# Attention stage: softmax sum and DVE's reciprocal moved into PSUM, with scores, exponentials and value matmuls split into half-steps

A Trainium2 kernel in raw Bass, reviewed for correctness before it was run.

## The reference

~~~python
import numpy as np
import jax
import jax.numpy as jnp
def _softmax(x, axis=-1):
    return jax.nn.softmax(x, axis=axis)
def _gelu(x):
    return jax.nn.gelu(x, approximate=True)
def _silu(x):
    return jax.nn.silu(x)
def _sigmoid(x):
    return jax.nn.sigmoid(x)
def _layernorm(x, axis=-1, eps=1e-05):
    m = jnp.mean(x, axis=axis, keepdims=True)
    v = jnp.var(x, axis=axis, keepdims=True)
    return (x - m) / jnp.sqrt(v + eps)
def _scatter_add(tgt, idx, src, axis=0):
    return tgt.at[idx].add(src)
def _segment_sum(src, seg, n):
    return jax.ops.segment_sum(src, seg, n)
kernel_name = 'mk_flamingo_gated_d1_seqx_r4_3ae2ac'
def setup_inputs(seed: int=0):
    np.random.seed(seed)
    _w = jnp.asarray
    def _rec_inputs():
        import jax
        import jax.numpy as jnp
        _rk = jax.random.key(seed)
        x = -0.0002928 + 1 * jax.random.normal(jax.random.fold_in(_rk, 1), (8, 512, 256), jnp.float32)
        _lenS = 512 - jax.random.randint(jax.random.fold_in(_rk, 7), (8,), 0, max(1, 512 // 4) + 1, jnp.int32)
        _lenS2 = 512 - jax.random.randint(jax.random.fold_in(_rk, 8), (8,), 0, max(1, 512 // 4) + 1, jnp.int32)
        _ctx_1024P = jax.random.normal(jax.random.fold_in(_rk, 11), (8, 16, 256), jnp.float32)
        _ctx_1024c = jax.random.dirichlet(jax.random.fold_in(_rk, 511), 0.3 * jnp.ones((16,), jnp.float32), (8, 512))
        _ctx_1024t = jnp.einsum('bsk,bkd->bsd', _ctx_1024c, _ctx_1024P)
        _ctx_1024t = _ctx_1024t * jax.lax.rsqrt(jnp.mean(jnp.square(_ctx_1024t)) + 1e-12) * 0.953939
        ctx_1024 = -1.39393e-06 + 0.999914 * (_ctx_1024t + 0.3 * jax.random.normal(jax.random.fold_in(_rk, 611), (8, 512, 256), jnp.float32))
        _g = jax.random.normal(jax.random.fold_in(_rk, 9001), (2, 1), jnp.float32)
        _g = jnp.sign(_g) * jnp.maximum(jnp.abs(_g), 1.0) + (_g == 0) * 1.0
        g_xattn = _g[0]
        g_ffn = _g[1]
        return (x, ctx_1024, g_xattn, g_ffn)
    x, ctx_1024, g_xattn, g_ffn = _rec_inputs()
    def _L0_xattn_setup():
        import jax, jax.numpy as jnp
        import numpy as np
        B, S, D, H = (2, 512, 256, 16)
        DK = D // H
        key = jax.random.key(seed)
        ks = jax.random.split(key, 11)
        s = 1.0 / np.sqrt(D)
        w = lambda k: jax.random.normal(k, (D, D), jnp.float32) * s
        b = lambda k: jax.random.normal(k, (D,), jnp.float32) * s
        return {'query': jax.random.normal(ks[0], (B, S, D), jnp.float32), 'key': jax.random.normal(ks[1], (B, S, D), jnp.float32), 'value': jax.random.normal(ks[2], (B, S, D), jnp.float32), 'Wq': w(ks[3]), 'bq': b(ks[4]), 'Wk': w(ks[5]), 'bk': b(ks[6]), 'Wv': w(ks[7]), 'bv': b(ks[8]), 'Wo': w(ks[9]), 'bo': b(ks[10])}
    _L0_xattn_all = _L0_xattn_setup()
    _L0_xattn_in = {k: v for k, v in _L0_xattn_all.items() if k in ('Wq', 'bq', 'Wk', 'bk', 'Wv', 'bv', 'Wo', 'bo')}
    del _L0_xattn_all
    def _L0_ffn_setup():
        import jax, jax.numpy as jnp
        import numpy as np
        QMAX = 127.0
        def _ste_round(v):
            return v + jax.lax.stop_gradient(jnp.round(v) - v)
        def _act_fake_quant(x, clip_factor):
            scale = jax.nn.sigmoid(clip_factor) * jnp.max(jnp.abs(x)) / QMAX
            return jnp.clip(_ste_round(x / scale), -QMAX - 1.0, QMAX) * scale
        def _weight_fake_quant(w):
            scale = jnp.max(jnp.abs(w), axis=1, keepdims=True) / QMAX
            return jnp.clip(_ste_round(w / scale), -QMAX - 1.0, QMAX) * scale
        key = jax.random.key(seed)
        k1, k2, k3, k4 = jax.random.split(key, 4)
        B, S, H, I = (8, 2048, 256, 704)
        return {'x': jax.random.normal(k1, (B, S, H), dtype=jnp.float32), 'clip_x': jnp.full((1,), 4.0, dtype=jnp.float32), 'clip_down': jnp.full((1,), 4.0, dtype=jnp.float32), 'w_gate': jax.random.normal(k2, (I, H), dtype=jnp.float32) * 0.02, 'w_up': jax.random.normal(k3, (I, H), dtype=jnp.float32) * 0.02, 'w_down': jax.random.normal(k4, (H, I), dtype=jnp.float32) * 0.02}
    _L0_ffn_all = _L0_ffn_setup()
    _L0_ffn_in = {k: v for k, v in _L0_ffn_all.items() if k in ('clip_x', 'clip_down', 'w_gate', 'w_up', 'w_down')}
    del _L0_ffn_all
    return {'x': x, 'ctx_1024': ctx_1024, 'g_xattn': g_xattn, 'g_ffn': g_ffn, 'L0_xattn_Wq': _L0_xattn_in['Wq'], 'L0_xattn_bq': _L0_xattn_in['bq'], 'L0_xattn_Wk': _L0_xattn_in['Wk'], 'L0_xattn_bk': _L0_xattn_in['bk'], 'L0_xattn_Wv': _L0_xattn_in['Wv'], 'L0_xattn_bv': _L0_xattn_in['bv'], 'L0_xattn_Wo': _L0_xattn_in['Wo'], 'L0_xattn_bo': _L0_xattn_in['bo'], 'L0_ffn_clip_x': _L0_ffn_in['clip_x'], 'L0_ffn_clip_down': _L0_ffn_in['clip_down'], 'L0_ffn_w_gate': _L0_ffn_in['w_gate'], 'L0_ffn_w_up': _L0_ffn_in['w_up'], 'L0_ffn_w_down': _L0_ffn_in['w_down']}
def reference(x, ctx_1024, g_xattn, g_ffn, L0_xattn_Wq, L0_xattn_bq, L0_xattn_Wk, L0_xattn_bk, L0_xattn_Wv, L0_xattn_bv, L0_xattn_Wo, L0_xattn_bo, L0_ffn_clip_x, L0_ffn_clip_down, L0_ffn_w_gate, L0_ffn_w_up, L0_ffn_w_down):
    import jax
    import jax.numpy as jnp
    def _L0_xattn_ref(query, key, value, Wq, bq, Wk, bk, Wv, bv, Wo, bo):
        import jax, jax.numpy as jnp
        import numpy as np
        B, S, D, H = (2, 512, 256, 16)
        DK = D // H
        Bq, Sq, _ = query.shape
        Sk = key.shape[1]
        q = (query @ Wq + bq).reshape(Bq, Sq, H, DK)
        k = (key @ Wk + bk).reshape(Bq, Sk, H, DK)
        v = (value @ Wv + bv).reshape(Bq, Sk, H, DK)
        scores = jnp.einsum('bqhd,bkhd->hbqk', q, k) / np.sqrt(DK)
        attn = jax.nn.softmax(scores.reshape(H * Bq, Sq, Sk), axis=0).reshape(H, Bq, Sq, Sk)
        out = jnp.einsum('hbqk,bkhd->bqhd', attn, v).reshape(Bq, Sq, H * DK)
        return out @ Wo + bo
    def _L0_ffn_ref(x, clip_x, clip_down, w_gate, w_up, w_down):
        import jax, jax.numpy as jnp
        import numpy as np
        QMAX = 127.0
        def _ste_round(v):
            return v + jax.lax.stop_gradient(jnp.round(v) - v)
        def _act_fake_quant(x, clip_factor):
            scale = jax.nn.sigmoid(clip_factor) * jnp.max(jnp.abs(x)) / QMAX
            return jnp.clip(_ste_round(x / scale), -QMAX - 1.0, QMAX) * scale
        def _weight_fake_quant(w):
            scale = jnp.max(jnp.abs(w), axis=1, keepdims=True) / QMAX
            return jnp.clip(_ste_round(w / scale), -QMAX - 1.0, QMAX) * scale
        xq = _act_fake_quant(x, clip_x[0])
        gate = jnp.einsum('bsh,ih->bsi', xq, _weight_fake_quant(w_gate))
        up = jnp.einsum('bsh,ih->bsi', xq, _weight_fake_quant(w_up))
        h = _act_fake_quant(jax.nn.silu(gate) * up, clip_down[0])
        return jnp.einsum('bsi,hi->bsh', h, _weight_fake_quant(w_down))
    x = x + jnp.tanh(g_xattn[0]) * _L0_xattn_ref(_layernorm(x, axis=-1), ctx_1024, ctx_1024, L0_xattn_Wq, L0_xattn_bq, L0_xattn_Wk, L0_xattn_bk, L0_xattn_Wv, L0_xattn_bv, L0_xattn_Wo, L0_xattn_bo)
    x = x + jnp.tanh(g_ffn[0]) * _L0_ffn_ref(_layernorm(x, axis=-1), L0_ffn_clip_x, L0_ffn_clip_down, L0_ffn_w_gate, L0_ffn_w_up, L0_ffn_w_down)
    return x
_drawn_inputs = setup_inputs
def setup_inputs(seed=0):
    import zlib
    import numpy as np
    out = dict(_drawn_inputs(seed))
    spreads = {}
    factors = {'L0_ffn_w_gate': 4.686, 'L0_ffn_w_up': 4.669, 'L0_ffn_w_down': 4.595}
    for name, (base, spread) in spreads.items():
        noise = np.random.default_rng([zlib.crc32(name.encode()), seed]).standard_normal(out[name].shape)
        drawn = base * np.exp(spread * noise) if base else spread * noise
        out[name] = jnp.asarray(drawn.astype(out[name].dtype))
    for name, factor in factors.items():
        out[name] = (out[name] * factor).astype(out[name].dtype)
    return out
~~~

## The kernel before

This version passed the check below.

Parts that the change does not touch are left out, as marked.

~~~python
from contextlib import ExitStack
import concourse.bass as bass
from concourse import mybir
F32 = mybir.dt.float32
BF16 = mybir.dt.bfloat16
ALU = mybir.AluOpType
ACT = mybir.ActivationFunctionType
AX = mybir.AxisListType
RMAX = bass.bass_isa.ReduceOp.max
P = 128
B, S, D, H = 8, 512, 256, 16
DK = D // H
NC = S // P
DC = D // P
CT = B * P
BANK = 512
I = 704
IC = (I + P - 1) // P
IL = I - (IC - 1) * P
EPS = 1e-5
QMAX = 127.0
MAGIC = 12582912.0
LOWEST = -3.0e38
K_PARTS = (0, 0, 1, 1, 0, 2, 1, 2)
Q_PARTS = (0, 1, 0, 1, 2, 0, 2, 1)
def bcast_rows(vec, n):
    return vec.rearrange("(a n) -> a n", a=1).to_broadcast([P, n])
def add_identity(pool, tile, value, done):
    pool.memset(tile, 0.0).then_inc(done, 1)
    pool.wait_ge(done, 1)
    pool.affine_select(out=tile, in_=tile, compare_op=ALU.not_equal, fill=value, base=0,
                       pattern=[[-1, P]], channel_multiplier=1).then_inc(done, 1)
class Chain:
    def __init__(self, eng, sem):
        self.eng, self.sem, self.n = eng, sem, 0
    def __call__(self, ins):
        self.n += 1
        ins.then_inc(self.sem, 1)
        self.eng.wait_ge(self.sem, self.n)
KRING = 4
NT = NC * B
TB = 4
def prepare(nc, sem, x, ctx_in, wq, bq, wk, bk, wv, bv, wg, wu, wd, k_stack, q_stack, keep):
# ... lines 44 to 46 left out
    UB, GB = 3, 3
    with ExitStack() as es:
        def sb(name, shape, dt=F32):
            return es.enter_context(nc.sbuf_tensor(name, shape, dt))
# ... lines 51 to 78 left out
        psT = es.enter_context(nc.psum_tensor("psT", [P, 2, BANK], F32))
        psP = es.enter_context(nc.psum_tensor("psP", [P, 4, BANK], F32))
        psV = es.enter_context(nc.psum_tensor("psV", [P, 2, BANK], F32))
# ... lines 82 to 89 left out
        TR = 2 * DC * 2
        UN = 8
        units = [(m, dc, n) for m in range(2) for dc in range(DC) for n in range(2)]
        with nc.Block() as block:
            @block.sync
            def _(sp):
# ... lines 96 to 101 left out
                for dst, src in ((bk_s, bk), (bq_s, bq)):
                    sp.dma_start(dst[:], src.rearrange("(c p) -> p c", p=P), allow_slow_non_contiguous=True).then_inc(s["w_loaded"], 16)
                sp.dma_start(bv_s[:], bcast_rows(bv, D)).then_inc(s["w_loaded"], 16)
                load(1)
# ... lines 106 to 110 left out
                for c in range(NC):
# ... lines 112 to 114 left out
                    for g in range(2 * DC):
# ... lines 116 to 121 left out
                        for r, part in enumerate(plan):
                            sp.dma_start(stack[c, h0:h0 + H // DC, r * DK:(r + 1) * DK, :],
                                         parts[:, u % GB, part, :]).then_inc(stacked[u % GB], 16)
                for i in range(GB):
                    sp.wait_ge(stacked[i], 16 * 8 * len(range(i, NC * 2 * DC, GB)))
# ... lines 127 to 139 left out
            def _(pe):
                def turn(src, c, first):
                    for w in range(TR // 2):
                        k = first + w
# ... lines 144 to 280 left out
            def _(dve):
                step = Chain(dve, s["chain"])
                def variance(c):
# ... lines 284 to 290 left out
                    step(last)
                    nc.vector.tensor_scalar(ve[:], mv[:, :, 1], EPS, None, ALU.add).then_inc(s["var_ready"], 1)
                def normalise(c):
                    xc = xb[:, c % 2]
# ... lines 295 to 312 left out
                def store_v(c):
                    for b2 in range(B // 2):
# ... lines 315 to 319 left out
                        for j in range(2):
                            last = nc.vector.tensor_tensor(
                                vpad[:, c, 2 * b2 + j, :].rearrange("p (r e d) -> p r e d", e=3, d=DK)[:, :, 0:3:2, :],
                                psV[:, v % 2, j * D:(j + 1) * D].rearrange("p (r e d) -> p r e d", e=2, d=DK),
                                bv_s[:].rearrange("p (r e d) -> p r e d", e=2, d=DK), ALU.add)
                        last.then_inc(s["v_stored"], 1)
                def weight_steps():
# ... lines 327 to 334 left out
                    for src, _, at, rows, n in regions:
                        last = nc.vector.tensor_reduce(w_max[0:rows, at:at + n], src, AX.X, ALU.max,
                                                       apply_absolute_value=True)
                        yield
                    wstep(last)
                    wstep(nc.vector.tensor_scalar(w_scale[:], w_max[:], 1.0 / QMAX, None, ALU.mult))
                    wstep(nc.vector.reciprocal(w_inv[:], w_scale[:]))
                    for src, _, at, rows, n in regions:
                        for j in range(n):
                            last = nc.vector.tensor_scalar(src[:, j, :], src[:, j, :], w_inv[0:rows, at + j:at + j + 1],
                                                           MAGIC, ALU.mult, ALU.add)
                        yield
                    wstep(last)
# ... lines 348 to 358 left out
                for c in range(NC):
                    for i in range(UN):
# ... lines 361 to 370 left out
                        if u == 3:
                            copy_x(0)
                        if i == 1 and c + 1 < NC:
                            variance(c + 1)
                        if i == 3 and c + 1 < NC:
                            normalise(c + 1)
                        if c >= 1:
# ... lines 378 to 383 left out
def maxima(nc, sem, k_stack, q_stack, keep):
    shift = keep["shift"]
    LANES = 2
    UNITS = B // LANES * NC
    BUFS = 4
    RING = 4
    DIRECT = NC - 1
    PER = NC - 1
    with ExitStack() as es:
        k_head = es.enter_context(nc.sbuf_tensor("k_head", [P, 2, NC, CT], BF16))
        q_head = es.enter_context(nc.sbuf_tensor("q_head", [P, 2, NC, CT], BF16))
        copies = es.enter_context(nc.sbuf_tensor("copies", [P, RING, LANES * S], BF16))
        high = es.enter_context(nc.sbuf_tensor("high", [P, NC, LANES * S], BF16))
        ps = es.enter_context(nc.psum_tensor("ps_max", [P, BUFS, LANES * S], F32))
        loaded = [sem(f"head_loaded{i}") for i in range(2)]
        scored, copied, updated, high_set, folded = (
            sem(n) for n in ("max_scored", "max_copied", "max_updated", "high_set", "max_folded"))
        def copy_number(u):
            return (u // NC) * PER + u % NC
        def update_of(n):
            return (n // PER) * NC + n % PER
        with nc.Block() as block:
            @block.sync
            def _(sp):
# ... lines 408 to 410 left out
                with sp.Fori(0, H // 2 - 1) as r:
                    for i in range(2):
                        sp.wait_ge(scored, (r * 2 + (i + 1)) * UNITS)
                        nxt = r * 2 + (i + 2)
                        for head, stack in ((k_head, k_stack), (q_head, q_stack)):
                            sp.dma_start(head[:, i], stack[:, bass.ds(nxt, 1)].rearrange("c h p x -> p (c h) x")
                                         ).then_inc(loaded[i], 16)
                for h in range(H):
                    if h < KRING:
                        sp.dma_start(keep["ks"][:, h, :], k_stack[0, h]).then_inc(keep["k_loaded"][h], 16)
                    sp.dma_start(keep["qs"][:, h, :], q_stack[0, h]).then_inc(keep["q_loaded"][h], 16)
            @block.tensor
            def _(pe):
                def head(r, i, first):
                    pe.wait_ge(loaded[i], (r + 1) * 32)
                    for u in range(UNITS):
                        bp, kc = u // NC, u % NC
                        if not (first and u < BUFS):
                            if kc == DIRECT:
                                pe.wait_ge(updated, (r * 2 + i) * UNITS + (u - BUFS + 1))
                            else:
                                pe.wait_ge(copied, (r * 2 + i) * (UNITS // NC * PER) + (copy_number(u) - PER + 1))
                        for j in range(LANES):
                            b = bp * LANES + j
                            last = nc.tensor.matmul(
                                ps[:, u % BUFS, j * S:(j + 1) * S], k_head[:, i, kc, b * P:(b + 1) * P],
                                q_head[:, i].rearrange("p c (b q) -> p c b q", q=P)[:, :, b, :], start=True, stop=True)
                        last.then_inc(scored, 1)
                assert BUFS == NC
                head(0, 0, True)
                head(0, 1, False)
                with pe.Fori(1, H // 2) as r:
                    head(r, 0, False)
                    head(r, 1, False)
            @block.scalar
            def _(act):
                def head(r, i, first):
                    for u in range(UNITS):
                        if u % NC == DIRECT:
                            continue
                        n = copy_number(u)
                        act.wait_ge(scored, (r * 2 + i) * UNITS + (u + 1))
                        if not (first and n < RING):
                            before = update_of(n - RING + UNITS // NC * PER) - UNITS
                            act.wait_ge(updated, (r * 2 + i) * UNITS + (before + 1))
                        nc.scalar.activation(copies[:, n % RING, :], ps[:, u % BUFS, :], ACT.Copy).then_inc(copied, 1)
                assert (UNITS // NC * PER) % RING == 0
                head(0, 0, True)
                head(0, 1, False)
                with act.Fori(1, H // 2) as r:
                    head(r, 0, False)
                    head(r, 1, False)
            @block.vector
            def _(dve):
                nc.vector.memset(high[:], LOWEST).then_inc(high_set, 1)
                dve.wait_ge(high_set, 1)
                def head(r, i, first):
                    for u in range(UNITS):
                        kc = u % NC
                        if not (first and u < NC):
                            dve.wait_ge(updated, (r * 2 + i) * UNITS + (u - NC + 1))
                        if kc == DIRECT:
                            dve.wait_ge(scored, (r * 2 + i) * UNITS + (u + 1))
                            src = ps[:, u % BUFS, :]
                        else:
                            n = copy_number(u)
                            dve.wait_ge(copied, (r * 2 + i) * (UNITS // NC * PER) + (n + 1))
                            src = copies[:, n % RING, :]
                        nc.vector.tensor_tensor(high[:, kc, :], src, high[:, kc, :], ALU.max).then_inc(updated, 1)
                head(0, 0, True)
                head(0, 1, False)
                with dve.Fori(1, H // 2) as r:
                    head(r, 0, False)
                    head(r, 1, False)
                dve.wait_ge(updated, UNITS * H)
                nc.vector.tensor_tensor(shift[:], high[:, :, 0:S], high[:, :, S:2 * S], ALU.max).then_inc(folded, 1)
def attend(nc, sem, k_stack, q_stack, out_parts, ffn_small, keep):
    vpad, shift, ks, qs, out_s = keep["vpad"], keep["shift"], keep["ks"], keep["qs"], keep["out_s"]
    k_loaded, q_loaded = keep["k_loaded"], keep["q_loaded"]
    HB = B // 2
    STEPS = NC * H
    ALL = NC * STEPS
    LAG = 20
    SLAG = 17
    RING = 21
    def slot(i):
        i %= STEPS
        return RING if i == STEPS - 1 else i % RING
    def pool_share(i, ending):
        if ending and i >= STEPS - H:
            return 3 if i < STEPS - H // 2 else 2
        return 5 if i % 4 == 3 else 6
    with ExitStack() as es:
        def sb(name, shape, dt=F32):
            return es.enter_context(nc.sbuf_tensor(name, shape, dt))
        e = sb("e", [P, RING + 1, CT])
        total = sb("total", [P, CT])
        summed = sb("summed", [P, P])
        recip = sb("recip", [P, 2, P])
        minus = sb("minus", [P, P], BF16)
        zero_w = sb("zero_w", [P, P], BF16)
        ps = [es.enter_context(nc.psum_tensor(f"ps_att{i}", [P, CT], F32)) for i in range(2)]
        acc = es.enter_context(nc.psum_tensor("acc", [P, 4 * BANK], F32))
        (minus_set, zeros_set, scored, exped, sum_done, recip_ready, pool_scaled, dve_scaled, multiplied, gathered,
         stored) = (sem(n) for n in ("minus_set", "zeros_set", "scored", "exped", "sum_done", "recip_ready",
                                     "pool_scaled", "dve_scaled", "multiplied", "gathered", "stored"))
        with nc.Block() as block:
            @block.sync
            def _(sp):
                def chunk(qc, first, last):
                    for i in range(STEPS):
                        if i == LAG + 2 and not first:
                            store(qc - 1)
                        if last and i + KRING >= STEPS:
                            continue
                        sp.wait_ge(scored, qc * STEPS + (i + 1))
                        nxt = (i + KRING) % STEPS
                        sp.dma_start(ks[:, nxt % KRING, :], k_stack[nxt // H, nxt % H]
                                     ).then_inc(k_loaded[nxt % KRING], 16)
                        if not last and i >= STEPS - H:
                            h = i % H
                            sp.dma_start(qs[:, h, :], q_stack[bass.ds(qc + 1, 1), h].rearrange("a p x -> (a p) x")
                                         ).then_inc(q_loaded[h], 16)
                def store(qc):
                    sp.wait_ge(gathered, qc + 1)
                    for b in range(B):
                        rows = slice(32 * (b % HB), 32 * (b % HB + 1))
                        sp.dma_start(
                            out_parts[bass.ds(qc, 1), :, b, :].rearrange("a (r p) q -> p (a r) q", p=32),
                            out_s[rows, :].rearrange("p (r b q) -> p r b q", b=2, q=P)[:, :, b // HB, :]).then_inc(stored, 16)
                chunk(0, True, False)
                with sp.Fori(1, NC - 1) as qc:
                    chunk(qc, False, False)
                chunk(NC - 1, False, True)
                wo, bo, *scalars = ffn_small
                sp.dma_start(keep["wo_s"][:], wo.rearrange("(c p) n -> p c n", p=P)).then_inc(keep["small_loaded"], 16)
                sp.dma_start(keep["bo_s"][:], bcast_rows(bo, D)).then_inc(keep["small_loaded"], 16)
                for j, g in enumerate(scalars):
                    sp.dma_start(keep["gates"][:, j:j + 1], bcast_rows(g, 1)).then_inc(keep["small_loaded"], 16)
                sp.wait_ge(scored, ALL)
                for c in range(NC):
                    if c == NC - 1:
                        store(c)
                    sp.wait_ge(stored, 16 * B * (c + 1))
                    sp.dma_start(keep["oT"][:, c], out_parts[c].rearrange("(m p) b q -> p m (b q)", p=P)
                                 ).then_inc(keep["o_loaded"][c], 16)
            @block.tensor
            def _(pe):
                def scores(qc, i, waited):
                    n = qc * STEPS + i
                    kc, h = i // H, i % H
                    pe.wait_ge(k_loaded[i % KRING], (qc * (STEPS // KRING) + (i // KRING + 1)) * 16)
                    if kc == 0:
                        pe.wait_ge(q_loaded[h], (qc + 1) * 16)
                    if waited:
                        pe.wait_ge(exped, n - 1)
                    for half in range(2):
                        nc.tensor.matmul(
                            ps[i % 2][:, half * BANK:(half + 1) * BANK], minus[:],
                            shift_at(qc, kc).to_broadcast([P, HB, P]),
                            start=True, stop=False, skip_group_check=True)
                        for j in range(HB):
                            b = half * HB + j
                            last = nc.tensor.matmul(ps[i % 2][:, b * P:(b + 1) * P], ks[:, i % KRING, b * P:(b + 1) * P],
                                                    qs[:, h, b * P:(b + 1) * P], start=False, stop=j == HB - 1,
                                                    skip_group_check=True)
                    last.then_inc(scored, 1)
                def shift_at(qc, kc):
                    return shift[:, kc, bass.ds(qc * P, P)].rearrange("p (a q) -> p a q", a=1)
                def times_v(done, i):
                    kc, h = i // H, i % H
                    pe.wait_ge(pool_scaled, done)
                    pe.wait_ge(dve_scaled, done)
                    for b in range(B):
                        col = ((h // 2) * 2 + b // HB) * P
                        grp = 32 * (b % HB)
                        v_col = (h // 2) * 3 * DK + DK * (h % 2)
                        last = nc.tensor.matmul(acc[grp:grp + 32, col:col + P], vpad[:, kc, b, v_col:v_col + 32],
                                                e[:, slot(i), b * P:(b + 1) * P], start=False, stop=False,
                                                skip_group_check=True)
                    last.then_inc(multiplied, 1)
                def clear():
                    for j in range(4):
                        nc.tensor.matmul(acc[:, j * BANK:(j + 1) * BANK], zero_w[:],
                                         zero_w[:, 0:1].to_broadcast([P, BANK]), start=True, stop=False,
                                         skip_group_check=True)
                pe.wait_ge(minus_set, 2)
                pe.wait_ge(zeros_set, 1)
                clear()
                def chunk(qc, first):
                    for i in range(STEPS):
                        scores(qc, i, not (first and i < 2))
                        if i == LAG and not first:
                            pe.wait_ge(gathered, qc)
                            clear()
                        if i >= LAG or not first:
                            times_v(qc * STEPS + (i - LAG + 1), (i - LAG) % STEPS)
                chunk(0, True)
                with pe.Fori(1, NC) as qc:
                    chunk(qc, False)
                for i in range(STEPS - LAG, STEPS):
                    times_v((NC - 1) * STEPS + i + 1, i)
            @block.scalar
            def _(act):
                def gather(done):
                    act.wait_ge(multiplied, done)
                    nc.scalar.activation(out_s[:], acc[:], ACT.Copy).then_inc(gathered, 1)
                def chunk(qc, first):
                    for i in range(STEPS):
                        n = qc * STEPS + i
                        act.wait_ge(scored, n + 1)
                        if not (first and i < RING):
                            act.wait_ge(multiplied, qc * STEPS + (i - RING + 1))
                        nc.scalar.activation(e[:, slot(i), :], ps[i % 2][:], ACT.Exp, scale=DK ** -0.5).then_inc(exped, 1)
                        if i == LAG - 1 and not first:
                            gather(qc * STEPS)
                chunk(0, True)
                with act.Fori(1, NC) as qc:
                    chunk(qc, False)
                act.wait_ge(stored, (NC - 1) * 16 * B)
                gather(ALL)
            @block.gpsimd
            def _(pool):
                add_identity(pool, minus[:], -1.0, minus_set)
                pool.memset(zero_w[:], 0.0).then_inc(zeros_set, 1)
                def chunk(qc, ending):
                    for i in range(STEPS):
                        kc = i // H
                        if i % H == 0:
                            pool.wait_ge(recip_ready, qc * NC + (kc + 1))
                        share = pool_share(i, ending)
                        part = e[:, slot(i), 0:share * P].rearrange("p (b q) -> p b q", q=P)
                        nc.gpsimd.tensor_tensor(part, part, recip[:, kc % 2, :].rearrange("p (a q) -> p a q", a=1)
                                                .to_broadcast([P, share, P]), ALU.mult).then_inc(pool_scaled, 1)
                with pool.Fori(0, NC - 1) as qc:
                    chunk(qc, False)
                chunk(NC - 1, True)
            @block.vector
            def _(dve):
                def scale(i, ending=False):
                    kc = (i // H) % NC
                    share = pool_share(i % STEPS, ending)
                    part = e[:, slot(i), share * P:CT].rearrange("p (b q) -> p b q", q=P)
                    nc.vector.tensor_tensor(part, part, recip[:, kc % 2, :].rearrange("p (a q) -> p a q", a=1)
                                            .to_broadcast([P, B - share, P]), ALU.mult).then_inc(dve_scaled, 1)
                SUMS = H + 1
                def chunk(qc, first):
                    for i in range(STEPS):
                        kc, h = i // H, i % H
                        done = qc * (NC * SUMS) + kc * SUMS
                        dve.wait_ge(exped, qc * STEPS + (i + 1))
                        if h == 0:
                            nc.vector.tensor_copy(total[:], e[:, slot(i), :]).then_inc(sum_done, 1)
                        else:
                            dve.wait_ge(sum_done, done + h)
                            nc.vector.tensor_tensor(total[:], total[:], e[:, slot(i), :], ALU.add).then_inc(sum_done, 1)
                        if h == H - 1:
                            dve.wait_ge(sum_done, done + H)
                            nc.vector.tensor_reduce(summed[:], total[:].rearrange("p (b q) -> p q b", q=P), AX.X,
                                                    ALU.add).then_inc(sum_done, 1)
                            dve.wait_ge(sum_done, done + H + 1)
                            if not (first and kc < 2):
                                dve.wait_ge(pool_scaled, qc * STEPS + (i + 1 - 2 * H))
                            nc.vector.reciprocal(recip[:, kc % 2, :], summed[:]).then_inc(recip_ready, 1)
                        if i >= SLAG or not first:
                            if h == SLAG % H:
                                dve.wait_ge(recip_ready, qc * NC + (i - SLAG + STEPS) // H - NC + 1)
                            scale(i - SLAG)
                chunk(0, True)
                with dve.Fori(1, NC) as qc:
                    chunk(qc, False)
                for i in range(STEPS - SLAG, STEPS):
                    if i % H == 0:
                        dve.wait_ge(recip_ready, NC * NC)
                    scale(i, True)
def ffn(nc, sem, x, out, keep):
    wT, wd_T, w_scale, wd_row = keep["wT"], keep["wd_T"], keep["w_scale"], keep["wd_row"]
    wo_s, bo_s, gates, oT, hs = keep["wo_s"], keep["bo_s"], keep["gates"], keep["oT"], keep["hs"]
    x_v = x.rearrange("b (c p) d -> c p b d", p=P)
    o_v = out.rearrange("b (c p) d -> c p b d", p=P)
    NB = NT // TB
    PAIRS = B // 2
    LO, HI = MAGIC - QMAX - 1.0, MAGIC + QMAX
    with ExitStack() as es:
        def sb(name, shape, dt=F32):
            return es.enter_context(nc.sbuf_tensor(name, shape, dt))
        ident_b = sb("ident_b4", [P, P], BF16)
        minus_exp = sb("minus_exp", [P, 2])
        tanh_g = sb("tanh_g", [P, 2])
        clip = sb("clip", [P, 2])
        x2 = sb("x2", [P, NT, D])
        xn = sb("xn", [P, NT, D])
        xmax = sb("xmax", [P, NC])
        amax = sb("amax", [P, 4])
        x_scale = sb("x_scale", [P, 3])
        h_scale = sb("h_scale", [P, 3])
        hmax = sb("hmax", [P, NB * IC // 2])
        gscale = sb("gscale", [P, 2 * IC])
        row = sb("row", [P, D])
        s = {n: sem("f_" + n) for n in (
            "w_loaded", "id_b", "pad_set", "exp_ready", "tanh_ready", "bias_ready", "x_biased", "y_ready", "y_scaled",
            "x2_ready", "var_ready", "root_ready", "xmax_ready", "xmax_all", "x_scales", "rounded", "clipped",
            "xq_ready", "xq_turned", "xqT_ready", "gu_ready", "sil_ready", "u_ready", "h_dve", "h_pool", "hmax_ready",
            "hmax_all", "h_scales", "h_rounded", "h_clipped", "hq_ready", "hq_act", "down_ready", "down_used", "sum_ready", "chain1", "chain2")}
        x_loaded = [sem(f"f_x_loaded{i}") for i in range(NC)]
        written = sem("f_written")
        with ExitStack() as e1:
            def sb1(name, shape, dt=F32):
                return e1.enter_context(nc.sbuf_tensor(name, shape, dt))
# ... lines 720 to 726 left out
            psY = e1.enter_context(nc.psum_tensor("psY", [P, 8, BANK], F32))
            with nc.Block() as block:
# ... lines 729 to 733 left out
                def _(pool):
                    pool.wait_ge(s["bias_ready"], 1)
                    for c in range(NC):
                        pool.wait_ge(x_loaded[c], 16)
                        for half in range(2):
                            t = slice(c * B + half * TB, c * B + (half + 1) * TB)
                            nc.gpsimd.tensor_tensor(x2[:, t, :], x2[:, t, :], bo_g[:].rearrange("p (a n) -> p a n", a=1)
                                                    .to_broadcast([P, TB, D]), ALU.add).then_inc(s["x_biased"], 1)
                    pool.wait_ge(s["x_biased"], 2 * NC)
                    add_identity(pool, ident_b[:], 1.0, s["id_b"])
                    pool.wait_ge(s["xmax_ready"], 1)
                    nc.gpsimd.partition_all_reduce(amax[:, 1:2], amax[:, 0:1], P, RMAX).then_inc(s["xmax_all"], 1)
                @block.tensor
                def _(pe):
                    pe.wait_ge(keep["small_loaded"], 16 * 6)
                    for n in range(NT // 2):
# ... lines 750 to 754 left out
                        for j in range(2):
                            b = 2 * b2 + j
                            for m in range(DC):
                                last = nc.tensor.matmul(psY[:, n % 8, j * D:(j + 1) * D], oT[:, c, m, b * P:(b + 1) * P],
                                                        wo_s[:, m, :], start=m == 0, stop=m == DC - 1)
                        last.then_inc(s["y_ready"], 1)
                @block.scalar
                def _(act):
                    act.wait_ge(keep["small_loaded"], 16 * 6)
                    nc.scalar.activation(tanh_g[:], gates[:, 0:2], ACT.Tanh).then_inc(s["tanh_ready"], 1)
                    nc.scalar.activation(minus_exp[:], gates[:, 2:4], ACT.Exp, scale=-1.0).then_inc(s["exp_ready"], 1)
                    act.wait_ge(s["tanh_ready"], 1)
                    def root_of(c):
# ... lines 768 to 770 left out
                    for n in range(NT // 2):
                        act.wait_ge(s["y_ready"], n + 1)
                        nc.scalar.activation(xn[:, 2 * n:2 * n + 2, :], psY[:, n % 8, :].rearrange("p (a n) -> p a n", a=2),
                                             ACT.Copy, scale=tanh_g[:, 0:1]).then_inc(s["y_scaled"], 1)
                        if n % PAIRS == PAIRS - 2 and n >= PAIRS:
                            root_of(n // PAIRS - 1)
                    root_of(NC - 1)
                @block.vector
                def _(dve):
# ... lines 780 to 783 left out
                    def residual(c):
                        for b2 in range(PAIRS):
# ... lines 786 to 788 left out
                            dve.wait_ge(s["x_biased"], n // 2 + 1)
                            nc.vector.tensor_tensor(x2[:, t, :], xn[:, t, :], x2[:, t, :], ALU.add).then_inc(s["x2_ready"], 1)
                            if b2:
                                statistics(n - 1)
# ... lines 793 to 798 left out
                    def variance(c):
# ... lines 800 to 802 left out
                        t = slice(c * B, (c + 1) * B)
                        nc.vector.tensor_scalar(ve[:, t], mv[:, t, 1], EPS, None, ALU.add).then_inc(s["var_ready"], 1)
                    def normalise(c):
                        t = slice(c * B, (c + 1) * B)
# ... lines 807 to 809 left out
                        step(nc.vector.tensor_tensor(tmp[:, t], tmp[:, t], ve[:, t], ALU.mult))
                        step(nc.vector.tensor_scalar(tmp[:, t], tmp[:, t], -0.5, 1.5, ALU.mult, ALU.add))
                        step(nc.vector.tensor_tensor(rstd[:, t], rstd[:, t], tmp[:, t], ALU.mult))
                        for k in range(c * B, (c + 1) * B):
# ... lines 814 to 816 left out
                        step(nc.vector.tensor_reduce(xmax[:, c:c + 1], xn[:, t, :], AX.XY, ALU.max,
                                                     apply_absolute_value=True))
                    for c in range(NC):
                        residual(c)
# ... lines 821 to 823 left out
                    dve.wait_ge(s["exp_ready"], 1)
                    step(nc.vector.tensor_scalar(clip[:], minus_exp[:], 1.0, None, ALU.add))
                    step(nc.vector.reciprocal(clip[:], clip[:]))
                    normalise(NC - 1)
# ... lines 828 to 833 left out
        FIRST = 2
        GB, UB, SB = 2, 4, 5
        POOL_J = (2, 4)
        DVE_J = tuple(j for j in range(IC) if j not in POOL_J)
        with ExitStack() as e2:
            xq = e2.enter_context(nc.sbuf_tensor("xq", [P, 2, TB, D], BF16))
            xqT = e2.enter_context(nc.sbuf_tensor("xqT", [P, 2, DC, BANK], BF16))
            sil = e2.enter_context(nc.sbuf_tensor("sil", [P, SB, BANK], F32))
            up = e2.enter_context(nc.sbuf_tensor("up", [P, 2, BANK], F32))
            psX = e2.enter_context(nc.psum_tensor("psX", [P, 2, 2 * BANK], BF16))
            psG = e2.enter_context(nc.psum_tensor("psG", [P, GB, BANK], F32))
            psU = e2.enter_context(nc.psum_tensor("psU", [P, UB, BANK], F32))
# ... lines 846 to 861 left out
            with nc.Block() as block:
                @block.scalar
                def _(act):
                    def rounds(n):
                        blk = xn[:, n * TB:(n + 1) * TB, :]
                        nc.scalar.activation(blk, blk, ACT.Copy, scale=x_scale[:, 2:3], bias=MAGIC).then_inc(s["rounded"], 1)
                    def turned(n):
                        act.wait_ge(s["xq_turned"], n + 1)
# ... lines 870 to 876 left out
                    for n in range(NB):
                        for j in range(IC):
# ... lines 879 to 883 left out
                            nc.scalar.activation(sil[0:rows, k % SB, :], psG[0:rows, k % GB, :], ACT.Silu,
                                                 scale=gscale[0:rows, j:j + 1]).then_inc(s["sil_ready"], 1)
                            if j in POOL_J:
                                m = counts(k)[1]
                                if m >= 2:
                                    act.wait_ge(s["h_pool"], m - 1)
                                nc.scalar.activation(up[0:rows, m % 2, :], psU[0:rows, k % UB, :], ACT.Copy,
                                                     scale=gscale[0:rows, IC + j:IC + j + 1]).then_inc(s["u_ready"], 1)
                            if j == 1 and n + 3 < NB:
                                rounds(n + 3)
# ... lines 894 to 989 left out
        with ExitStack() as e3:
            hq = e3.enter_context(nc.sbuf_tensor("hq", [P, 2, IC, BANK], BF16))
            DVE_H = 4
            psD = e3.enter_context(nc.psum_tensor("psD", [P, 4, 2 * BANK], F32))
            with nc.Block() as block:
# ... lines 995 to 1028 left out
                def _(pool):
                    for n in range(NB):
                        pool.wait_ge(s["down_used"], n + 1)
                        blk = slice(n * TB, (n + 1) * TB)
                        nc.gpsimd.tensor_tensor(xn[:, blk, :], xn[:, blk, :], x2[:, blk, :], ALU.add).then_inc(s["sum_ready"], 1)
                @block.tensor
                def _(pe):
# ... lines 1036 to 1053 left out
def flamingo_block(nc, x, ctx_in, g_x, g_f, wq, bq, wk, bk, wv, bv, wo, bo, clip_x, clip_d, wg, wu, wd, out):
    k_stack = nc.dram_tensor("k_stack", [NC, H, P, CT], BF16, kind="Internal").ap()
    q_stack = nc.dram_tensor("q_stack", [NC, H, P, CT], BF16, kind="Internal").ap()
    out_parts = nc.dram_tensor("out_parts", [NC, D, B, P], F32, kind="Internal").ap()
    with ExitStack() as ctx:
        def sem(name):
            return ctx.enter_context(nc.semaphore(name))
        def sb(name, shape, dt):
            return ctx.enter_context(nc.sbuf_tensor(name, shape, dt))
        V_LEN = (H // 2) * 3 * DK
# ... lines 1064 to 1093 left out
        with ExitStack() as att:
            keep["shift"] = att.enter_context(nc.sbuf_tensor("shift", [P, NC, S], BF16))
# ... lines 1096 to 1099 left out
_INS = ["x", "ctx_1024", "g_xattn", "g_ffn", "L0_xattn_Wq", "L0_xattn_bq", "L0_xattn_Wk", "L0_xattn_bk",
        "L0_xattn_Wv", "L0_xattn_bv", "L0_xattn_Wo", "L0_xattn_bo", "L0_ffn_clip_x", "L0_ffn_clip_down",
        "L0_ffn_w_gate", "L0_ffn_w_up", "L0_ffn_w_down"]
def kernel(**inputs):
# ... lines 1104 to 1109 left out
    for name in _INS:
        a = _np.ascontiguousarray(inputs[name])
        arrays[f"in_{name}_dram"] = a
        args.append(nc.dram_tensor(f"in_{name}_dram", a.shape, _mybir.dt.from_np(a.dtype), kind="ExternalInput").ap())
    out = nc.dram_tensor("out_dram", (B, S, D), F32, kind="ExternalOutput").ap()
# ... lines 1115 to 1118 left out
~~~

## The change

The vector engine's running sum and its copy of the reciprocal move to PSUM, so that its additions onto that sum (all but the first of each key chunk) and its scaling take only one SBUF input and stop competing with GpSimd for the shared SBUF read interface. To free the banks, each score buffer shrinks from two banks to one. Scores, exponentials and value matmuls now run in half-steps of four batches, with `scored`, `exped` and `sum_done` recounted to match. The first half of the value matmul starts as soon as GpSimd has finished its part, and only the second half waits for the vector engine.

~~~diff
--- before.py
+++ after.py
@@ -503,17 +503,18 @@
     with ExitStack() as es:
         def sb(name, shape, dt=F32):
             return es.enter_context(nc.sbuf_tensor(name, shape, dt))
         e = sb("e", [P, RING + 1, CT])
-        total = sb("total", [P, CT])
         summed = sb("summed", [P, P])
         recip = sb("recip", [P, 2, P])
         minus = sb("minus", [P, P], BF16)
         zero_w = sb("zero_w", [P, P], BF16)
-        ps = [es.enter_context(nc.psum_tensor(f"ps_att{i}", [P, CT], F32)) for i in range(2)]
+        ps = [es.enter_context(nc.psum_tensor(f"ps_att{i}", [P, BANK], F32)) for i in range(2)]
+        total = es.enter_context(nc.psum_tensor("total", [P, BANK], F32))
+        recip_v = es.enter_context(nc.psum_tensor("recip_v", [P, 2, P], F32))
         acc = es.enter_context(nc.psum_tensor("acc", [P, 4 * BANK], F32))
-        (minus_set, zeros_set, scored, exped, sum_done, recip_ready, pool_scaled, dve_scaled, multiplied, gathered,
-         stored) = (sem(n) for n in ("minus_set", "zeros_set", "scored", "exped", "sum_done", "recip_ready",
+        (minus_set, zeros_set, scored, exped, sum_done, recip_ready, recip_copied, pool_scaled, dve_scaled, multiplied, gathered,
+         stored) = (sem(n) for n in ("minus_set", "zeros_set", "scored", "exped", "sum_done", "recip_ready", "recip_copied",
                                      "pool_scaled", "dve_scaled", "multiplied", "gathered", "stored"))
         with nc.Block() as block:
             @block.sync
             def _(sp):
@@ -522,9 +523,9 @@
                         if i == LAG + 2 and not first:
                             store(qc - 1)
                         if last and i + KRING >= STEPS:
                             continue
-                        sp.wait_ge(scored, qc * STEPS + (i + 1))
+                        sp.wait_ge(scored, qc * (2 * STEPS) + (2 * i + 2))
                         nxt = (i + KRING) % STEPS
                         sp.dma_start(ks[:, nxt % KRING, :], k_stack[nxt // H, nxt % H]
                                      ).then_inc(k_loaded[nxt % KRING], 16)
                         if not last and i >= STEPS - H:
@@ -546,50 +547,49 @@
                 sp.dma_start(keep["wo_s"][:], wo.rearrange("(c p) n -> p c n", p=P)).then_inc(keep["small_loaded"], 16)
                 sp.dma_start(keep["bo_s"][:], bcast_rows(bo, D)).then_inc(keep["small_loaded"], 16)
                 for j, g in enumerate(scalars):
                     sp.dma_start(keep["gates"][:, j:j + 1], bcast_rows(g, 1)).then_inc(keep["small_loaded"], 16)
-                sp.wait_ge(scored, ALL)
+                sp.wait_ge(scored, 2 * ALL)
                 for c in range(NC):
                     if c == NC - 1:
                         store(c)
                     sp.wait_ge(stored, 16 * B * (c + 1))
                     sp.dma_start(keep["oT"][:, c], out_parts[c].rearrange("(m p) b q -> p m (b q)", p=P)
                                  ).then_inc(keep["o_loaded"][c], 16)
             @block.tensor
             def _(pe):
-                def scores(qc, i, waited):
-                    n = qc * STEPS + i
+                def scores(qc, i, half, waited):
                     kc, h = i // H, i % H
-                    pe.wait_ge(k_loaded[i % KRING], (qc * (STEPS // KRING) + (i // KRING + 1)) * 16)
-                    if kc == 0:
-                        pe.wait_ge(q_loaded[h], (qc + 1) * 16)
+                    if half == 0:
+                        pe.wait_ge(k_loaded[i % KRING], (qc * (STEPS // KRING) + (i // KRING + 1)) * 16)
+                        if kc == 0:
+                            pe.wait_ge(q_loaded[h], (qc + 1) * 16)
                     if waited:
-                        pe.wait_ge(exped, n - 1)
-                    for half in range(2):
-                        nc.tensor.matmul(
-                            ps[i % 2][:, half * BANK:(half + 1) * BANK], minus[:],
-                            shift_at(qc, kc).to_broadcast([P, HB, P]),
-                            start=True, stop=False, skip_group_check=True)
-                        for j in range(HB):
-                            b = half * HB + j
-                            last = nc.tensor.matmul(ps[i % 2][:, b * P:(b + 1) * P], ks[:, i % KRING, b * P:(b + 1) * P],
-                                                    qs[:, h, b * P:(b + 1) * P], start=False, stop=j == HB - 1,
-                                                    skip_group_check=True)
+                        pe.wait_ge(exped, qc * (2 * STEPS) + (2 * i + half - 1))
+                    nc.tensor.matmul(ps[half][:], minus[:], shift_at(qc, kc).to_broadcast([P, HB, P]),
+                                     start=True, stop=False, skip_group_check=True)
+                    for j in range(HB):
+                        b = half * HB + j
+                        last = nc.tensor.matmul(ps[half][:, j * P:(j + 1) * P], ks[:, i % KRING, b * P:(b + 1) * P],
+                                                qs[:, h, b * P:(b + 1) * P], start=False, stop=j == HB - 1,
+                                                skip_group_check=True)
                     last.then_inc(scored, 1)
                 def shift_at(qc, kc):
                     return shift[:, kc, bass.ds(qc * P, P)].rearrange("p (a q) -> p a q", a=1)
-                def times_v(done, i):
+                def times_v(done, i, half):
                     kc, h = i // H, i % H
                     pe.wait_ge(pool_scaled, done)
-                    pe.wait_ge(dve_scaled, done)
-                    for b in range(B):
+                    if half:
+                        pe.wait_ge(dve_scaled, done)
+                    for b in range(half * HB, (half + 1) * HB):
                         col = ((h // 2) * 2 + b // HB) * P
                         grp = 32 * (b % HB)
                         v_col = (h // 2) * 3 * DK + DK * (h % 2)
                         last = nc.tensor.matmul(acc[grp:grp + 32, col:col + P], vpad[:, kc, b, v_col:v_col + 32],
                                                 e[:, slot(i), b * P:(b + 1) * P], start=False, stop=False,
                                                 skip_group_check=True)
-                    last.then_inc(multiplied, 1)
+                    if half:
+                        last.then_inc(multiplied, 1)
                 def clear():
                     for j in range(4):
                         nc.tensor.matmul(acc[:, j * BANK:(j + 1) * BANK], zero_w[:],
                                          zero_w[:, 0:1].to_broadcast([P, BANK]), start=True, stop=False,
@@ -598,31 +598,34 @@
                 pe.wait_ge(zeros_set, 1)
                 clear()
                 def chunk(qc, first):
                     for i in range(STEPS):
-                        scores(qc, i, not (first and i < 2))
-                        if i == LAG and not first:
-                            pe.wait_ge(gathered, qc)
-                            clear()
-                        if i >= LAG or not first:
-                            times_v(qc * STEPS + (i - LAG + 1), (i - LAG) % STEPS)
+                        for half in range(2):
+                            scores(qc, i, half, not (first and i == 0))
+                            if i == LAG and half == 0 and not first:
+                                pe.wait_ge(gathered, qc)
+                                clear()
+                            if i >= LAG or not first:
+                                times_v(qc * STEPS + (i - LAG + 1), (i - LAG) % STEPS, half)
                 chunk(0, True)
                 with pe.Fori(1, NC) as qc:
                     chunk(qc, False)
                 for i in range(STEPS - LAG, STEPS):
-                    times_v((NC - 1) * STEPS + i + 1, i)
+                    for half in range(2):
+                        times_v((NC - 1) * STEPS + i + 1, i, half)
             @block.scalar
             def _(act):
                 def gather(done):
                     act.wait_ge(multiplied, done)
                     nc.scalar.activation(out_s[:], acc[:], ACT.Copy).then_inc(gathered, 1)
                 def chunk(qc, first):
                     for i in range(STEPS):
-                        n = qc * STEPS + i
-                        act.wait_ge(scored, n + 1)
                         if not (first and i < RING):
                             act.wait_ge(multiplied, qc * STEPS + (i - RING + 1))
-                        nc.scalar.activation(e[:, slot(i), :], ps[i % 2][:], ACT.Exp, scale=DK ** -0.5).then_inc(exped, 1)
+                        for half in range(2):
+                            act.wait_ge(scored, qc * (2 * STEPS) + (2 * i + half + 1))
+                            nc.scalar.activation(e[:, slot(i), half * BANK:(half + 1) * BANK], ps[half][:], ACT.Exp,
+                                                 scale=DK ** -0.5).then_inc(exped, 1)
                         if i == LAG - 1 and not first:
                             gather(qc * STEPS)
                 chunk(0, True)
                 with act.Fori(1, NC) as qc:
@@ -650,39 +653,45 @@
                 def scale(i, ending=False):
                     kc = (i // H) % NC
                     share = pool_share(i % STEPS, ending)
                     part = e[:, slot(i), share * P:CT].rearrange("p (b q) -> p b q", q=P)
-                    nc.vector.tensor_tensor(part, part, recip[:, kc % 2, :].rearrange("p (a q) -> p a q", a=1)
+                    nc.vector.tensor_tensor(part, part, recip_v[:, kc % 2, :].rearrange("p (a q) -> p a q", a=1)
                                             .to_broadcast([P, B - share, P]), ALU.mult).then_inc(dve_scaled, 1)
-                SUMS = H + 1
+                SUMS = 2 * H
                 def chunk(qc, first):
                     for i in range(STEPS):
                         kc, h = i // H, i % H
                         done = qc * (NC * SUMS) + kc * SUMS
-                        dve.wait_ge(exped, qc * STEPS + (i + 1))
                         if h == 0:
-                            nc.vector.tensor_copy(total[:], e[:, slot(i), :]).then_inc(sum_done, 1)
+                            dve.wait_ge(exped, qc * (2 * STEPS) + (2 * i + 2))
+                            nc.vector.tensor_tensor(total[:], e[:, slot(i), 0:BANK], e[:, slot(i), BANK:CT],
+                                                    ALU.add).then_inc(sum_done, 1)
                         else:
-                            dve.wait_ge(sum_done, done + h)
-                            nc.vector.tensor_tensor(total[:], total[:], e[:, slot(i), :], ALU.add).then_inc(sum_done, 1)
+                            for half in range(2):
+                                dve.wait_ge(exped, qc * (2 * STEPS) + (2 * i + half + 1))
+                                dve.wait_ge(sum_done, done + (2 * h - 1 + half))
+                                nc.vector.tensor_tensor(total[:], total[:], e[:, slot(i), half * BANK:(half + 1) * BANK],
+                                                        ALU.add).then_inc(sum_done, 1)
                         if h == H - 1:
-                            dve.wait_ge(sum_done, done + H)
+                            dve.wait_ge(sum_done, done + (SUMS - 1))
                             nc.vector.tensor_reduce(summed[:], total[:].rearrange("p (b q) -> p q b", q=P), AX.X,
                                                     ALU.add).then_inc(sum_done, 1)
-                            dve.wait_ge(sum_done, done + H + 1)
+                            dve.wait_ge(sum_done, done + SUMS)
                             if not (first and kc < 2):
                                 dve.wait_ge(pool_scaled, qc * STEPS + (i + 1 - 2 * H))
                             nc.vector.reciprocal(recip[:, kc % 2, :], summed[:]).then_inc(recip_ready, 1)
+                            dve.wait_ge(recip_ready, qc * NC + (kc + 1))
+                            nc.vector.tensor_copy(recip_v[:, kc % 2, :], recip[:, kc % 2, :]).then_inc(recip_copied, 1)
                         if i >= SLAG or not first:
                             if h == SLAG % H:
-                                dve.wait_ge(recip_ready, qc * NC + (i - SLAG + STEPS) // H - NC + 1)
+                                dve.wait_ge(recip_copied, qc * NC + (i - SLAG + STEPS) // H - NC + 1)
                             scale(i - SLAG)
                 chunk(0, True)
                 with dve.Fori(1, NC) as qc:
                     chunk(qc, False)
                 for i in range(STEPS - SLAG, STEPS):
                     if i % H == 0:
-                        dve.wait_ge(recip_ready, NC * NC)
+                        dve.wait_ge(recip_copied, NC * NC)
                     scale(i, True)
 def ffn(nc, sem, x, out, keep):
     wT, wd_T, w_scale, wd_row = keep["wT"], keep["wd_T"], keep["w_scale"], keep["wd_row"]
     wo_s, bo_s, gates, oT, hs = keep["wo_s"], keep["bo_s"], keep["gates"], keep["oT"], keep["hs"]
~~~

## The check

The check is the build for the chip, then a run in the instruction-level simulator with its race detector on. The run must end, and the outputs must be finite and agree with the reference within bounds. The ways it can end:

A. it passes
B. a data race: two accesses to the same memory (SBUF, PSUM or DRAM) that nothing orders, a PSUM bank conflict among them
C. a semaphore race: a wait that different increments can meet, or an increment or clear that is not ordered with a wait and can change what the wait sees
D. deadlock or hang: instructions wait on each other for ever, whether the build finds the cycle, the simulator stops, or the run times out
E. NaN or inf turns up in an output or on the way
F. wrong values: finite, but they differ from the reference by more than the check allows
G. a read of memory that was never written or still holds another tile's data, or an access out of bounds
H. the build refuses the kernel: no space, an operand or instruction that the hardware rules do not allow, or a check of the builder such as low-precision accumulation
I. the chip stops the program with an error

## The review, before the run

**Value matmul against the two scalers (highest risk).** Each step of `e` is scaled in place by two engines. GpSimd takes batches `0:share` and DVE takes `share:B`. PE used to wait for both before all eight matmuls. Now `times_v` waits on `pool_scaled` for each half, but on DVE only under `if half: pe.wait_ge(dve_scaled, done)`. Half 0 reads batches 0 to 3, so it is safe only if `share >= 4`.

- Normally `pool_share` returns 5 or 6, so half 0 is entirely GpSimd's and the shorter wait is enough.
- In the last chunk, `if ending and i >= STEPS - H` returns 3 for steps 48 to 55 and 2 for steps 56 to 63. GpSimd uses this through `chunk(NC - 1, True)` and DVE through `scale(i, True)`.
- In those steps DVE writes batch 3, or batches 2 and 3. PE's tail `times_v((NC - 1) * STEPS + i + 1, i, half)` reads them at half 0.

Could another wait cover it? At step 48 with half 0, PE has seen `pool_scaled >= 241`. Its latest DVE wait is `dve_scaled >= 240`, from step 47. GpSimd's step 48 waited only for `recip_ready >= 16`, which DVE signals before its tail scaling starts. No path leads from DVE's scale of step 48 to PE's read of `e[:, slot(48), 3*P:4*P]`. The read and the write are unordered, and PE may also multiply unscaled exponentials. The pattern repeats over 16 steps.

**PSUM space.** `ps` takes two banks, `total` one, `recip_v` 1 KiB and `acc` four banks. If `psum_tensor` rounds to a bank, that is exactly eight. If it packs bytes, `acc` starts at 7 KiB and its 512-column matmuls cross banks. The code shown does not settle this; it is the second doubt.

**Score buffers.** Step `i`, half `half` reuses `ps[half]` from step `i-1`, whose exponential is number `2i+half-1` of the chunk. That is the value waited for, also across chunks. ACT waits for `2i+half+1`. Both match one increment per half.

**K and Q reload.** SP waits for `2*i + 2` in `scored`, so both halves have read the slot. The final wait is `2 * ALL`.

**Sum.** Each key chunk makes 1 + 15·2 + 1 = 32 increments, equal to `SUMS = 2 * H`. The wait `done + (2*h - 1 + half)` names the preceding add, the reduce waits for 31 and the reciprocal for 32. The next chunk overwrites `total` only after the reduce was waited for. Folding two halves and then reducing four blocks gives the same eight-batch sum.

**Reciprocals.** The copy follows a wait on `recip_ready`. At `h == 1`, scaling waits for `qc*NC + kc` in `recip_copied`, which is the previous key chunk. The tail waits for 16 at step 48. Slot `kc % 2` is rewritten only after DVE's scales of `kc-2`, which are covered by the `sum_done` waits on the later additions and the reduce, and GpSimd's reads are covered by the `pool_scaled` wait.

**Exponential ring.** ACT's `multiplied` wait stays ahead of both half writes, and `multiplied` counts once per step after half 1. Slot reuse is unchanged.

**Accumulator.** After the first `clear` at the start, `clear` runs once in each later chunk, at `i == LAG` and half 0, after `gathered`. ACT's gather needs step 63's second half, which PE issues at `i == 19`, so there is no cycle.

**Progress.** PE needs step `i-20` scaled at step `i`. DVE scales it at its step `i-3`, and its scores are already issued. No deadlock was found.

**Operand rules.** Every DVE instruction has at most one PSUM tensor input, as the Trainium skill's PSUM page requires. PSUM writes are fp32, and GpSimd still reads the SBUF `recip`.

The least trusted place is the conditional `dve_scaled` wait in `times_v`, taken together with the ending values of `pool_share`.

Chances: A 4%, B 84%, C 1%, D 1%, E 1%, F 3%, G 1%, H 4%, I 1%.

Forecast: B

## The result

The version failed with a data race.

~~~text
RaceCondition: Single-core race (core 0)
READ(e) without proper synchronization with prior op WRITE(e) which is DVE instruction #1272, but this READ is only synchronized with DVE instructions through #1271.
Prior Instruction I-8983 : DVE TensorTensor wait:S[recip_copied]>=16 out=[dt.float32@e_set+6528:[[22528, 128], [1, 640]]] in=[dt.float32@e_set+6528:[[22528, 128], [1, 640]], dt.float32@recip_v_set+128:[[256, 128], [0, 5], [1, 128]]] op=AluOpType.mult  update:S[dve_scaled]++1
Current Instruction I-6436 :  PE Matmult out=[dt.float32@acc_set+196608:[[2048, 32], [1, 128]]] in=[dt.float32@e_set+6528:[[22528, 128], [1, 128]], dt.float32@arena_set+18560:[[24576, 128], [1, 32]]] start_tensor_calc=False stop_tensor_calc=False tile_size=(128, 32) tile_position=(0, 96) 
~~~

## The repair

A later version passed the same check. Against the failing version:

~~~diff
--- before.py
+++ after.py
@@ -571,20 +571,20 @@
                         b = half * HB + j
                         last = nc.tensor.matmul(ps[half][:, j * P:(j + 1) * P], ks[:, i % KRING, b * P:(b + 1) * P],
                                                 qs[:, h, b * P:(b + 1) * P], start=False, stop=j == HB - 1,
                                                 skip_group_check=True)
                     last.then_inc(scored, 1)
                 def shift_at(qc, kc):
                     return shift[:, kc, bass.ds(qc * P, P)].rearrange("p (a q) -> p a q", a=1)
                 def times_v(done, i, half):
                     kc, h = i // H, i % H
-                    pe.wait_ge(pool_scaled, done)
-                    if half:
+                    if half == 0:
+                        pe.wait_ge(pool_scaled, done)
                         pe.wait_ge(dve_scaled, done)
                     for b in range(half * HB, (half + 1) * HB):
                         col = ((h // 2) * 2 + b // HB) * P
                         grp = 32 * (b % HB)
                         v_col = (h // 2) * 3 * DK + DK * (h % 2)
                         last = nc.tensor.matmul(acc[grp:grp + 32, col:col + P], vpad[:, kc, b, v_col:v_col + 32],
                                                 e[:, slot(i), b * P:(b + 1) * P], start=False, stop=False,
                                                 skip_group_check=True)
                     if half:
~~~

## Why

**The fault.** `times_v` waits for the vector engine only before its second half:

`if half:` / `pe.wait_ge(dve_scaled, done)`

Half 0 reads batches 0 to 3 of a step of `e` behind `pe.wait_ge(pool_scaled, done)` alone. That is enough only while GpSimd scales all four of those batches, which means `share >= 4`. `pool_share` returns 5 or 6 in ordinary steps. In the last chunk the line `if ending and i >= STEPS - H` returns 3 for steps 48 to 55 and 2 for steps 56 to 63. Of those four batches DVE then owns batch 3, or batches 2 and 3, through `e[:, slot(i), share * P:CT]`, and half 0 still reads them.

**Reading the message.** Each partition of `e` holds 22 slots of 1024 elements, which matches the printed stride 22528.

- Offset 6528 is 6·1024 + 384, so it is slot 6, starting at column 3·128, which is batch 3.
- Slot 6 belongs to steps 6, 27 and 48. The write carries `wait:S[recip_copied]>=16`, and in the tail DVE loop, which starts at step 47, that wait is issued only where `i % H == 0`, at step 48.
- The write covers 640 elements, the five batches left over from a share of 3. Its second input at `recip_v_set+128` is slot 1, which fits `kc = 3`.
- The read is 128 elements at the same offset, with `tile_position=(0, 96)`. That is group 32·3, again batch 3. The output at `acc_set+196608` is partition 96, column 0, as `h = 0` requires.

So the pair is DVE's scaling of step 48 and PE's matmul for batch 3 of step 48. Batches 0 to 2 come earlier in half 0 but are in GpSimd's share, so batch 3 is the first possible offender.

**What PE knew.** For step 48 of the last chunk `done` is 192 + 49 = 241. PE's latest wait on DVE was 240, from the second half of step 47. In the tail loop the DVE instruction just before the scaling of step 48 is the scaling of step 47. That agrees with "only synchronized with DVE instructions through #1271" when the write is #1272. GpSimd's path adds nothing: its fourth key chunk waits for `recip_ready` at 16, which DVE raises before its tail scaling.

**The repair.** The lines that cure it are `if half == 0:` and the `pe.wait_ge(dve_scaled, done)` now beneath it. PE waits for DVE's whole step before the first value matmul, whatever the share. Half 1 needs no wait of its own: it runs later in PE's program with the same `done`, and these counters only rise. This adds the missing order, so it is a cure and not a silenced check.

Putting `pe.wait_ge(pool_scaled, done)` under the same condition is not part of the cure. It only drops a repeated wait in half 1. The repair also gives up the early start of half 0 in the steps where it was safe.

**Not settled.** The message reports one pair. That the other 15 ending steps had the same gap follows from the code; the run stopped at the first. Whether the computed values were wrong is not shown. Keeping the split wait and making the ending shares at least 4 would remove the overlap too; not run.

## On a chip

Yes, it can do harm: nothing in the code makes half 0 wait for DVE's part of the step, so it could multiply exponentials that DVE had not yet scaled. Some attention outputs would then be wrong, and nothing shown would report it. This rests on the code and on the Trainium skill's architecture overview, which calls engines independent processors and unsynchronised access to the same memory a real hazard. How often the timing would go wrong is not shown.

## The review in hindsight

The review was right in letter, place and step. What decided it was turning the new wait into a condition on a number, "it is safe only if `share >= 4`", and then checking every return of `pool_share`, including the ending branch with 3 and 2. It also looked for a covering path, comparing `pool_scaled >= 241` with `dve_scaled >= 240`, and ruled out the indirect one through `recip_ready`. The tool named that same write and read, at batch 3 of step 48.

Its second doubt, how the PSUM tensors are packed, was left open. The failing version got through the build and into the simulator, and the repaired version, whose repair leaves those allocations alone, passed.

## What to carry to other kernels

When one wait is split so that part of the work starts earlier, write down which engine produces each slice the early part reads, and check it against every value the split point can take, including special cases for the last trips. Here the ordinary shares of 5 and 6 made the shorter wait safe, and the ending shares of 3 and 2 did not. Where one wait before the first reader is meant to cover later readers on the same engine, check that those reads are issued after it and cannot be pulled ahead, that they need no higher count, and that the semaphore only rises.
